# A change to a kernel

A Trainium2 kernel in raw Bass. Each change is traced through the code before it is run; then its result is given, and at the end why.

## The inputs

From the reference program:

~~~python
kernel_name = 'mk_conv_seq_d4_conv_nchw128_r2_a26876'
~~~

The reference program's inputs, by name, type and shape:

~~~text
x: float32 [4, 64, 32, 32]
L0_conv_w1: float32 [64, 64]
L0_conv_b1: float32 [64]
L0_conv_w2: float32 [64, 64]
L0_conv_b2: float32 [64]
L0_conv_w3: float32 [64, 64]
L0_conv_b3: float32 [64]
L0_conv_wd1: float32 [64, 64]
L0_conv_bd1: float32 [64]
L0_conv_wd2: float32 [64, 64]
L0_conv_bd2: float32 [64]
L0_conv_alpha: float32 []
L1_conv_w1: float32 [64, 64, 3, 3]
L1_conv_alpha1: float32 [1]
L1_conv_gamma1: float32 [64]
L1_conv_beta1: float32 [64]
L1_conv_w2: float32 [64, 64, 3, 3]
L1_conv_alpha2: float32 [1]
L1_conv_gamma2: float32 [64]
L1_conv_beta2: float32 [64]
L2_conv_w1: float32 [64, 64, 3, 3]
L2_conv_w2: float32 [64, 64, 3, 3]
L2_conv_gamma1: float32 [64]
L2_conv_beta1: float32 [64]
L2_conv_mean1: float32 [64]
L2_conv_var1: float32 [64]
L2_conv_gamma2: float32 [64]
L2_conv_beta2: float32 [64]
L2_conv_mean2: float32 [64]
L2_conv_var2: float32 [64]
L3_conv_w1: float32 [16, 64]
L3_conv_g1: float32 [16]
L3_conv_b1: float32 [16]
L3_conv_x_min: float32 [16, 4]
L3_conv_x_max: float32 [16, 4]
L3_conv_y_min: float32 [16, 4]
L3_conv_y_max: float32 [16, 4]
L3_conv_g2: float32 [64]
L3_conv_b2: float32 [64]
~~~

## The kernel

This version passes the check below. Parts that the changes do not touch are left out, as marked.

~~~python
from contextlib import ExitStack
import concourse.bass as bass
from concourse import mybir
F32 = mybir.dt.float32
BF16 = mybir.dt.bfloat16
ALU = mybir.AluOpType
ACT = mybir.ActivationFunctionType
AX = mybir.AxisListType
NB, C, H, W = 4, 64, 32, 32
S2 = W // 2
HW = H * W
HALF = H * S2
JT = HW // 128
RP = H + 2
PAD = RP * S2
OC, BOX = 16, 4
EPS = 1e-5
MAGIC = 12582912.0
# ... lines 19 to 25 stand in the diff
P_COLS = 326
K_ID, K_AVG2, K_AVG8, K_AVGQ, K_IR, K_IR1, K_JW, K_JW1, K_MASK = 0, 128, 256, 384, 512, 544, 576, 608, 640
K_COLS = 644
# ... lines 29 to 48 stand in the diff
        for t in range(JT):
            uses.append(("S", b * JT + t))
            if b == 0 and t == 0:
                uses.append(("D", 0))
            if b + 1 < NB and t in (b_after(b), c_after(b), D_AFTER):
                uses.append(({b_after(b): "B", c_after(b): "C", D_AFTER: "D"}[t], b + 1))
    return uses
def build(nc, x, wa, wconv, par, cst, out):
# ... lines 57 to 63 left out
    with ExitStack() as ctx:
        def sb(name, shape, dt=F32):
            return ctx.enter_context(nc.sbuf_tensor(name, [128] + shape, dt))
        def sem(name):
            return ctx.enter_context(nc.semaphore(name))
        def sems(name, n):
            return [sem(f"{name}{i}") for i in range(n)]
        parm = sb("parm", [P_COLS])
        consts = sb("consts", [K_COLS])
# ... lines 73 to 79 left out
        rows_w = sb("rows_w", [OC, BOX * H])
# ... lines 81 to 95 left out
        ev_scale = sb("ev_scale", [2])
# ... lines 97 to 107 left out
        h_a = sb("h_a", [1])
        h_b = sb("h_b", [1])
        st2 = sb("st2", [OC, 6])
        f_mean, f_v, f_recip, f_rstd, f_mg, f_mgr = (sb(n, [OC]) for n in (
# ... lines 112 to 114 left out
        f_a = sb("f_a", [OC])
        f_b = sb("f_b", [OC])
        att = ExitStack()
        def sa(name, shape, dt=F32):
            return att.enter_context(nc.sbuf_tensor(name, [128] + shape, dt))
        xd = sa("xd", [NB, HW])
# ... lines 121 to 142 left out
        whalf = sa("whalf", [384])
# ... lines 144 to 154 left out
        x15 = sb("x15", [NB, HALF])
        q_in = sb("q_in", [2, HALF], BF16)
        xi = sb("xi", [NB, HALF], BF16)
        hs = sb("hs", [HALF])
        hblk = sb("hblk", [OC, 128])
        edge_buf = [rows_w[:].rearrange("q o n -> q (o n)")] + [box_t[:, i, :] for i in range(3)]
        xf, fo, ts = (box_t[:, i, :].rearrange("q (o n) -> q o n", o=OC) for i in range(3))
        ps = ctx.enter_context(nc.psum_tensor("ps", [128, 8, 512], F32))
# ... lines 163 to 166 left out
        def main(i, b):
            return parts[:, i, b, 0, S2:S2 + HALF]
        def side(i, b, half, skew):
            place = 2 if i == 2 else half
            q = slice(64 * half, 64 * half + 64)
            to_q = slice(64 * (1 - half), 64 * (1 - half) + 64) if i == 1 else q
            first = 0 if (skew and half) else S2
            o = parts[to_q, place, b, 1, first:first + HALF].rearrange("q (r s) -> q r s", s=S2)
            to, of = (slice(1, S2), slice(0, S2 - 1)) if half else (slice(0, S2 - 1), slice(1, S2))
            def moved(t):
                return t[q].rearrange("q (r s) -> q r s", s=S2)[:, :, of]
            return o[:, :, to], moved
        x_in = sems("x_in", NB)
        x_cast, x_top, x_res, x_mid, x_parts = (sem(n) for n in ("x_cast", "x_top", "x_res", "x_mid", "x_parts"))
        b_hi, b_res, b_mid, b_lo, b_rep = (sem(n) for n in ("b_hi", "b_res", "b_mid", "b_lo", "b_rep"))
        c_hi, c_top, c_res, c_mid, c_lo = (sem(n) for n in ("c_hi", "c_top", "c_res", "c_mid", "c_lo"))
        par_in, wa_in, cst_in, wconv_in = (sem(n) for n in ("par_in", "wa_in", "cst_in", "wconv_in"))
        w_sum, w_fold, w_parts, biases = (sem(n) for n in ("w_sum", "w_fold", "w_parts", "biases"))
        warm_zero, w_half, first_ready, first_act, bhalf_ready = (sem(n) for n in (
            "warm_zero", "w_half", "first_ready", "first_act", "bhalf_ready"))
        wsrc_in, edge_sum, edge_clip = sem("wsrc_in"), sem("edge_sum"), sem("edge_clip")
        act_step, d_done = sem("act_step"), sem("d_done")
        bc_ready, d_ready, s_ready = sem("bc_ready"), sem("d_ready"), sem("s_ready")
        max_ready, rz_ready, dz_ready, pv_done = sem("max_ready"), sem("rz_ready"), sem("dz_ready"), sem("pv_done")
        gen = sems("gen", 3)
        main_done, side_done, r_done = sems("main_done", 3), sems("side_done", 3), sem("r_done")
        conv_done = sems("conv_done", 4)
        wq_ready = sems("wq_ready", 4)
        wq_zero, borders_zero, skew_zero, hblk_zero = (sem(n) for n in (
            "wq_zero", "borders_zero", "skew_zero", "hblk_zero"))
        tanh_done, wmax_part, wmax_done = sem("tanh_done"), sem("wmax_part"), sem("wmax_done")
        rows_ready, cols_ready, cols_placed = sem("rows_ready"), sem("cols_ready"), sem("cols_placed")
        wp_ready, id_ready = sem("wp_ready"), sem("id_ready")
        ev_var, ev_sqrt, ev_ready = sem("ev_var"), sem("ev_sqrt"), sem("ev_ready")
        bn_mv, bn_avg, bn_var, bn_sqrt, bn_ready = (sems(n, 2) for n in (
# ... lines 202 to 212 stand in the diff
        chain = sem("dve_chain")
        pchain = sem("pool_chain")
        stored, f_out_dve = sem("stored"), sem("f_out_dve")
        warm = main(0, 0)
        block = ctx.enter_context(nc.Block())
        @block.sync
        def _(sp):
            sp.dma_start(xd[0:64, 0, :], x[:, 0:HW]).then_inc(x_in[0], 16)
            sp.dma_start(xd[64:128, 0, :], x[:, 0:HW]).then_inc(x_in[0], 16)
            sp.dma_start(consts[:], cst).then_inc(cst_in, 16)
            for b in range(1, NB):
                sp.dma_start(xd[0:64, b, :], x[:, b * HW:(b + 1) * HW]).then_inc(x_in[b], 16)
# ... lines 225 to 232 stand in the diff
        @block.tensor
        def _(pe):
            mm = nc.tensor.matmul
            pe.wait_ge(warm_zero, 1)
            for _ in range(WARM):
                mm(ps[:, 6, :], warm[:, 0:128], warm, start=True, stop=True)
            def project_first(kind):
                o = slot((kind, 0))
# ... lines 241 to 247 stand in the diff
                        pe.wait_ge(first_act, 2 * (n - 2))
                    elif uses[n - 3][0] == "D":
                        pe.wait_ge(d_done, by_dve[n - 3])
                    else:
                        pe.wait_ge(act_step, by_act[n - 3])
            def project(n, kind, b):
# ... lines 254 to 261 left out
                if kind == "D":
                    if b == 0:
                        pe.wait_ge(w_half, 3)
                    for t in range(JT):
                        cols = slice(128 * t, 128 * t + 128)
                        v = o[:, 64 * t:64 * t + 64]
                        if b < PLAIN:
                            last = mm(v, xd[:, b, cols], whalf[:, 320:384], start=True, stop=True)
# ... lines 270 to 272 left out
                        last = mm(v, x13[:, b - PLAIN, cols], w31[:, 320:384], start=False, stop=True)
                    last.then_inc(d_ready, 1)
                    return
                w0 = 0 if kind == "B" else 128
                for h in range(2):
                    cols = slice(512 * h, 512 * h + 512)
                    if b < PLAIN:
                        last = mm(o[:, cols], whalf[:, w0:w0 + 128], xd[:, b, cols], start=True, stop=True)
# ... lines 281 to 283 left out
                    last = mm(o[:, cols], w31[:, w0:w0 + 128], x13[:, b - PLAIN, cols], start=False, stop=True)
                last.then_inc(bc_ready, 1)
            def scores(n, g):
# ... lines 287 to 294 left out
                if g < DIRECT:
                    for h in range(2):
                        cols = slice(512 * h, 512 * h + 512)
                        last = mm(slot(("S", g))[:, cols], bhalf[:, 128 * g:128 * g + 128], c32[:, cols],
                                  start=True, stop=True)
                    last.then_inc(s_ready, 1)
# ... lines 301 to 303 left out
                for w, m in ((b11, c12), (b22, c12), (b31, c13)):
                    for h in range(2):
                        last = mm(o[:, 512 * h:512 * h + 512], w[:, b % 2, j], m[:, b % 2, 512 * h:512 * h + 512],
                                  start=w is b11, stop=w is b31)
                last.then_inc(s_ready, 1)
            def values(g):
# ... lines 310 to 321 left out
                for p in range(2):
                    last = mm(y[64 * p:64 * p + 64, :], dz[:, g % 4, :], probs[:, g % 3, 512 * p:512 * p + 512],
                              start=False, stop=t == JT - 1)
                last.then_inc(pv_done, 1)
# ... lines 326 to 331 left out
            mm(ps[:, 7, 64:128], b3b[0:64, :], wsp[0:64, 256:320], start=True, stop=True).then_inc(w_fold, 1)
# ... lines 333 to 341 left out
            def convolve(k, b, i):
                bank = ps[:, BANKS[k % 2][b], :]
                nbw = 3 if k < 2 else 2
                last_part = 2 if k < 3 else 0
                n = NB * k + b
                if k == 3:
                    pe.wait_ge(q_ready, 3 * (b + 1))
                else:
                    pe.wait_ge(main_done[i], n + 1)
                for kh in range(3):
                    mm(bank, wq[:, k, kh, :], parts[:, i, b, 0, S2 * kh:S2 * kh + HALF],
                       start=i == 0 and kh == 0, stop=False)
                if i == 1:
                    pe.wait_ge(side_done[0], 2 * (n + 1))
                    pe.wait_ge(side_done[1], 2 * (n + 1))
                    for kh in range(nbw):
                        for half in range(2):
                            o = slice(64 * (1 - half), 64 * (1 - half) + 64)
                            mm(bank[o], wside[:, k, kh, half, :], parts[:, half, b, 1, S2 * kh:S2 * kh + HALF],
                               start=False, stop=False)
                elif i == last_part:
                    if k < 3:
                        pe.wait_ge(side_done[2], 2 * (n + 1))
                    for kh in range(nbw):
                        last = mm(bank, wq[:, k, 3 + kh, :], parts[:, 2, b, 1, S2 * kh:S2 * kh + HALF],
                                  start=False, stop=kh == nbw - 1)
                if i == last_part:
                    last.then_inc(conv_done[k], 1)
            def keep_busy(n, bank):
                for _ in range(n):
                    mm(ps[:, bank, :], ident_bf[:], wq[:, 0, 0:4, :].rearrange("q a n -> q (a n)"),
# ... lines 373 to 383 stand in the diff
            pe.wait_ge(gen[0], NB - 1)
            convolve(0, 0, 0)
            convolve(0, 0, 1)
            values(NB * JT - 2)
            convolve(0, 0, 2)
            values(NB * JT - 1)
            pe.wait_ge(act_step, act_after[("S", NB * JT - 1)])
            for b in range(1, NB):
# ... lines 392 to 409 stand in the diff
                col = xi[:, b, :].rearrange("q (r s) -> q r s", s=S2)[:, :, s]
                pick = ident_bf[:].rearrange("q (p o x) -> q p o x", p=2, x=BOX)
                for x_ in range(BOX):
                    last = mm(ps[32 * x_:32 * x_ + 32, BANKS[1][b], 32 * s:32 * s + 32], col, pick[:, :, :, x_],
                              start=True, stop=True)
                return last
            def bottleneck(b):
                pe.wait_ge(xi_ready, b + 1)
                for i in range(3):
                    last = mm(ps[32 * b:32 * b + 32, H_BANK, :], wp[:, i, :], xi[:, b, :], start=i == 0, stop=i == 2)
                return last
            def residuals(b, h):
                for s in range(8 * h, 8 * h + 8):
                    last = residual(b, s)
                last.then_inc(xt_ready, 1)
# ... lines 425 to 427 left out
            convolve(3, 3, 0)
# ... lines 429 to 431 left out
            keep_busy(5, BANKS[0][3])
# ... lines 433 to 436 left out
            mm(ps[:, AVG_BANK, 0:2], consts[:, K_AVG8:K_AVG8 + 128], hmv[:], start=True, stop=True).then_inc(h_avg, 1)
            keep_busy(3, BANKS[0][3])
            pe.wait_ge(h_var, 1)
            mm(ps[:, HT_BANK, 0:1], consts[:, K_AVG8:K_AVG8 + 128], h_v[:], start=True, stop=True).then_inc(h_vavg, 1)
            residuals(2, 0)
            residuals(2, 1)
# ... lines 443 to 449 stand in the diff
            keep_busy(2, BANKS[0][3])
            pe.wait_ge(hblk_act, 2)
            pe.wait_ge(hblk_dve, 2)
            pe.wait_ge(rows_ready, 1)
            pe.wait_ge(cols_placed, NB)
# ... lines 455 to 461 stand in the diff
                pe.wait_ge(ts_act, g + 1)
                for o in range(4 * g, 4 * g + 4):
                    for x_ in range(BOX):
                        last = mm(ps[32 * x_:32 * x_ + 32, BANKS[0][g], 128 * (o % 4):128 * (o % 4) + 128],
                                  ts[:, o, 32 * x_:32 * x_ + 32],
                                  cols_blk[:, BOX * o + x_].rearrange("q b j -> q (b j)"), start=True, stop=True)
                last.then_inc(f_ready, 1)
# ... lines 469 to 479 left out
            mm(means, avg, st2[:, :, 4], start=False, stop=True).then_inc(f_avg, 1)
# ... lines 481 to 484 left out
            mm(variances, avg, f_sq[:, :, 1], start=False, stop=True).then_inc(f_vavg, 1)
        @block.scalar
        def _(act):
            act.dma_start(wsp[:, 0:256], wa[:, 0:256]).then_inc(wa_in, 16)
            act.dma_start(parm[:], par).then_inc(par_in, 16)
            act.dma_start(wsrc[:], wa[:, 256:512]).then_inc(wsrc_in, 16)
            def run(o, i, f, **kw):
                return nc.scalar.activation(o, i, f, **kw)
            def x_first(b):
                act.wait_ge(x_in[b], 32)
                run(x13[:, b - PLAIN, :], xd[:, b, :], ACT.Copy).then_inc(x_cast, 1)
            def first_out(kind, h):
                cols = slice(512 * h, 512 * h + 512)
                act.wait_ge(first_ready, 1 + h + 2 * (kind == "B"))
                o = slot((kind, 0))[:, cols]
                if kind == "C":
                    act.wait_ge(biases, 2)
                    run(c32[:, cols], o, ACT.Identity, bias=nb2[:], scale=-1.0).then_inc(first_act, 1)
                else:
                    run(b32[:, cols], o, ACT.Identity, bias=parm[:, P_B1:P_B1 + 1]).then_inc(first_act, 1)
            def b_out(b):
                act.wait_ge(b_res, b)
                act.wait_ge(bc_ready, 2 * b - 1)
                run(b32[:], slot(("B", b)), ACT.Identity, bias=parm[:, P_B1:P_B1 + 1]).then_inc(act_step, 1)
                act.wait_ge(act_step, act_after[("B", b)])
                run(b11[:, b % 2, :], b32[:], ACT.Copy).then_inc(b_hi, 1)
            def b_repeat(b):
                run(b31[64:128, b % 2, :], b32[64:128, :], ACT.Copy).then_inc(b_rep, 1)
            def c_out(b):
                act.wait_ge(c_res, b)
                act.wait_ge(bc_ready, 2 * b)
                run(c32[:], slot(("C", b)), ACT.Identity, bias=nb2[:], scale=-1.0).then_inc(act_step, 1)
# ... lines 517 to 539 left out
            run(c12[0:64, 0, :], c32[0:64, :], ACT.Copy).then_inc(c_top, 1)
            run(b11[:, 0, :], b32[:], ACT.Copy).then_inc(b_hi, 1)
            run(b31[64:128, 0, :], b32[64:128, :], ACT.Copy).then_inc(b_rep, 1)
            for kind, i in uses:
# ... lines 544 to 559 left out
                if i == NB * JT - 3:
                    act.wait_ge(wconv_in, 16)
                    run(wraw[:, 2:4, 0:512], wraw[:, 2:4, 0:512], ACT.Tanh).then_inc(tanh_done, 1)
            block0_out(NB - 1)
            act.wait_ge(ev_var, 1)
            run(ev_rstd[:], ev_var_r[:], ACT.Sqrt).then_inc(ev_sqrt, 1)
            act.wait_ge(bn_var[0], 1)
            run(bn_rstd[:, 0:1], bn_recip[:, 0:1], ACT.Sqrt).then_inc(bn_sqrt[0], 1)
            act.wait_ge(bn_ready[0], 2)
            for b in range(NB):
                image_out(1, b, ps[:, BANKS[0][b], :], ACT.Relu, bias=bn_b[:, 0:1], scale=bn_a[:, 0:1])
            act.wait_ge(cols_ready, 1)
            for b in range(NB):
                run(cols_blk[:, :, b, :], box_t[:, 2, :].rearrange("q (k j) -> q k j", j=W), ACT.Copy,
                    scale=consts[:, K_MASK + b:K_MASK + b + 1]).then_inc(cols_placed, 1)
            act.wait_ge(bn_var[1], 1)
            run(bn_rstd[:, 1:2], bn_recip[:, 1:2], ACT.Sqrt).then_inc(bn_sqrt[1], 1)
            act.wait_ge(bn_ready[1], 2)
            act.wait_ge(ev_ready, 1)
            def inner(b):
                act.wait_ge(conv_done[2], b + 1)
                if b < 2:
                    act.wait_ge(gen[2], b + 3)
                else:
# ... lines 584 to 618 stand in the diff
            for q in range(2):
                rows = slice(32 * q, 32 * q + 32)
                run(hblk[rows, :, rows], ps[rows, HT_BANK, :].rearrange("q (m o) -> q o m", o=OC), ACT.Copy)\
                    .then_inc(hblk_act, 1)
            x_out(3)
            for g in range(4):
                rows_out(g)
            act.wait_ge(f_ve, 1)
# ... lines 627 to 633 stand in the diff
        def _(dve):
            V = nc.vector
            links = [0]
            def link(ins):
                links[0] += 1
                ins.then_inc(chain, 1)
                dve.wait_ge(chain, links[0])
            V.memset(warm, 0.0).then_inc(warm_zero, 1)
            images = parts[:].rearrange("q i b a n -> q (i b a) n")
            shadows = parts[:, :, :, 1, :].rearrange("q i b (r s) -> q i b r s", s=S2)
            dve.wait_ge(warm_zero, 1)
            link(V.memset(images[:, :, 0:S2], 0.0))
            link(V.memset(images[:, :, PAD - S2:PAD], 0.0))
            link(V.memset(shadows[:, 0, :, :, S2 - 1], 0.0))
# ... lines 648 to 651 left out
            V.tensor_scalar(whalf[:, 0:256], wsp[:, 0:256], 0.5, None, ALU.mult).then_inc(w_half, 1)
            dve.wait_ge(par_in, 16)
            V.tensor_scalar(nb2[:], parm[:, P_B2:P_B2 + 1], -1.0, None, ALU.mult).then_inc(biases, 1)
            V.tensor_tensor(bd[:], parm[:, P_BD1:P_BD1 + 1], parm[:, P_BD2:P_BD2 + 1], ALU.add).then_inc(biases, 1)
            V.tensor_copy(b3b, parm[:, P_B3:P_B3 + 1].to_broadcast([128, 128])).then_inc(w_sum, 1)
            dve.wait_ge(wsrc_in, 16)
            V.tensor_tensor(wsp[:, 256:320], wsrc[:, 128:192], wsrc[:, 192:256], ALU.add).then_inc(w_sum, 1)
            dve.wait_ge(w_sum, 2)
            V.tensor_scalar(whalf[:, 256:320], wsp[:, 256:320], 0.5, None, ALU.mult).then_inc(w_half, 1)
            def x_top_copy(b):
                dve.wait_ge(x_in[b], 32)
                V.tensor_copy(x12[0:64, b - PLAIN, :], xd[0:64, b, :]).then_inc(x_top, 1)
# ... lines 664 to 666 left out
            def weight_parts():
# ... lines 668 to 671 left out
                V.tensor_scalar(whalf[:, 320:384], wsp[:, 320:384], 0.5, None, ALU.mult).then_inc(w_half, 1)
# ... lines 673 to 708 left out
            def side_copies(k, b, i):
                dve.wait_ge(main_done[i], NB * k + b + 1)
                for half in range(2):
                    o, moved = side(i, b, half, k == 2)
                    V.tensor_copy(o, moved(main(i, b))).then_inc(side_done[i], 1)
# ... lines 714 to 765 left out
            def tanh_weights(k):
                n = NA + 128
                w = wtmp[:, k - 2, 0:n]
                dve.wait_ge(wq_ready[k - 2], 5)
                link(V.tensor_scalar(w, wraw[:, k, 0:n], wden[:, k - 2:k - 1], 0.5, ALU.mult, ALU.add))
                link(V.tensor_scalar(w, w, LEVELS, MAGIC, ALU.mult, ALU.add))
                V.tensor_scalar(wq[:, k, 0:3, :], w[:, 0:NA].rearrange("q (a n) -> q a n", n=128), MAGIC,
                                LEVELS / 2, ALU.subtract, ALU.subtract).then_inc(wq_ready[k], 3)
                for o, i in place_b(k, w, 2):
                    V.tensor_scalar(o, i, MAGIC, LEVELS / 2, ALU.subtract, ALU.subtract).then_inc(wq_ready[k], 1)
                dve.wait_ge(wq_ready[k], 5)
                V.memset(wq[0:64, k, 0, 64:128], 0.0).then_inc(wq_ready[k], 1)
                V.memset(wq[64:128, k, 2, 0:64], 0.0).then_inc(wq_ready[k], 1)
                if k == 2:
                    side_weights(k)
# ... lines 781 to 784 left out
            def half_of_b():
                dve.wait_ge(first_act, 3)
                V.tensor_scalar(bhalf[:], b32[:, 0:128 * DIRECT], 0.5, None, ALU.mult).then_inc(bhalf_ready, 1)
# ... lines 788 to 790 left out
            for kind, i in uses:
# ... lines 792 to 802 left out
                if i == 1:
                    b_middle(0)
                if b + 1 < NB:
                    if t == c_after(b) + 1:
# ... lines 807 to 813 stand in the diff
                        x_top_copy(b + 2)
                    elif t == (6 if b == 0 else 1):
                        x_middle(b + 2)
                if b >= 1:
                    if t == 5:
                        side_copies(0, b - 1, 0)
# ... lines 820 to 843 left out
            def normalisation(k):
# ... lines 845 to 855 left out
                V.tensor_tensor(bn_a[:, c], bn_rstd[:, c], lsq_gain[:, c], ALU.mult).then_inc(bn_ready[k], 1)
                V.scalar_tensor_tensor(bn_b[:, c], bn_mg[:, c], bn_rstd[:, c], parm[:, P_L1B + k:P_L1B + k + 1],
                                       ALU.mult, ALU.add).then_inc(bn_ready[k], 1)
                dve.wait_ge(bn_ready[k], 2)
            def inner_normalisation():
                eg, eb, em = (parm[:, p:p + 2] for p in (P_L2G, P_L2B, P_L2M))
                dve.wait_ge(ev_sqrt, 1)
                link(V.tensor_tensor(ev_gain[:], ev_rstd[:], eg, ALU.mult))
                link(V.tensor_tensor(ev_shift[:], em, ev_gain[:], ALU.mult))
                link(V.tensor_tensor(ev_add[:], eb, ev_shift[:], ALU.subtract))
                link(V.tensor_scalar(ev_bias[:], ev_add[:], LEVELS, None, ALU.mult))
                link(V.tensor_scalar(ev_scale[:, 0:1], ev_gain[:, 0:1], 2.0, None, ALU.mult))
                V.tensor_scalar(ev_scale[:, 1:2], ev_gain[:, 1:2], 2.0 / LEVELS, None, ALU.mult).then_inc(ev_ready, 1)
                dve.wait_ge(ev_ready, 1)
# ... lines 870 to 877 stand in the diff
                split_residual(1, b)
# ... lines 879 to 889 stand in the diff
            V.memset(shadows[:, 1, :, RP - 2, :], 0.0).then_inc(skew_zero, 1)
            V.memset(shadows[64:128, 2, :, RP - 2, :], 0.0).then_inc(skew_zero, 1)
            normalisation(1)
            def add_residual(b):
                if b >= 2:
                    dve.wait_ge(gen[2], b - 1)
                V.scalar_tensor_tensor(tmp[:, b % 2, :], ps[:, BANKS[1][b], :], bn_a[:, 1:2], y1[:, b, :],
                                       ALU.mult, ALU.add).then_inc(sum_ready, 1)
            def round_inner(b):
                v = tmp[:, b % 2, :]
                dve.wait_ge(q_relu, b + 1)
                V.tensor_scalar(q_in[:, b % 2, :], v, MAGIC, MAGIC, ALU.add, ALU.subtract).then_inc(q_int, 1)
                dve.wait_ge(q_int, b + 1)
                v = q_in[:, b % 2, :]
                V.tensor_scalar(main(0, b), v, LEVELS, None, ALU.min).then_inc(q_ready, 1)
                for half in range(2):
                    o, moved = side(2, b, half, True)
                    V.tensor_scalar(o, moved(v), LEVELS, None, ALU.min).then_inc(q_ready, 1)
            def outer(b):
# ... lines 909 to 915 stand in the diff
                split_residual(2, b)
                split_second(2, b)
            add_residual(0)
# ... lines 919 to 922 left out
            add_residual(3)
            split_two(2)
            round_inner(0)
# ... lines 926 to 932 stand in the diff
            outer(2)
            outer(3)
            dve.wait_ge(h_raw, 1)
            link(V.bn_stats(hst[:], ps[:, H_BANK, :]))
# ... lines 937 to 939 left out
            link(V.tensor_tensor(h_dev[:], hmv[:, 0:1], ps[:, AVG_BANK, 0:1], ALU.subtract))
            V.scalar_tensor_tensor(h_v[:], h_dev[:], h_dev[:], hmv[:, 1:2], ALU.mult, ALU.add).then_inc(h_var, 1)
            link(V.tensor_scalar(h_gain[:], parm[:, P_G1:P_G1 + 1], 1.0 / LEVELS, None, ALU.mult))
            link(V.scalar_tensor_tensor(h_mg[:], ps[:, AVG_BANK, 0:1], -1.0, h_gain[:], ALU.mult, ALU.mult))
            dve.wait_ge(h_vavg, 1)
            link(V.tensor_scalar(h_ve_t[:], ps[:, HT_BANK, 0:1], LEVELS ** -2, EPS, ALU.mult, ALU.add))
            V.reciprocal(h_recip[:], h_ve_t[:]).then_inc(h_ve, 1)
            dve.wait_ge(h_sqrt, 1)
            V.tensor_tensor(h_a[:], h_rstd[:], h_gain[:], ALU.mult).then_inc(h_ab, 1)
# ... lines 949 to 956 left out
            for o in range(OC):
                if o % 4 == 0:
                    dve.wait_ge(f_ready, o // 4 + 1)
                last = V.bn_stats(st2[:, o, :], ps[:, BANKS[0][o // 4], 128 * (o % 4):128 * (o % 4) + 128])
            last.then_inc(f_stat, 1)
            dve.wait_ge(f_avg, 1)
            dve.wait_ge(f_stat, 1)
            link(V.tensor_copy(f_mean[:], ps[:, BANKS[1][0], 0:OC]))
            link(V.tensor_tensor(f_dev[:], st2[:, :, 1:5:3], f_mean[:].unsqueeze(2).to_broadcast([128, OC, 2]),
                                 ALU.subtract))
            V.scalar_tensor_tensor(f_sq[:], f_dev[:], 64.0, f_dev[:], ALU.mult, ALU.mult).then_inc(f_sqr, 1)
            link(V.scalar_tensor_tensor(f_mg[:], f_mean[:], -1.0, parm[:, P_G2:P_G2 + OC], ALU.mult, ALU.mult))
            dve.wait_ge(f_vavg, 1)
            link(V.tensor_scalar(f_v[:], ps[:, BANKS[1][1], 0:OC], 1.0 / 64, EPS, ALU.mult, ALU.add))
# ... lines 971 to 987 stand in the diff
            G = nc.gpsimd
            links = [0]
            def link(ins):
                links[0] += 1
                ins.then_inc(pchain, 1)
                pool.wait_ge(pchain, links[0])
# ... lines 994 to 996 left out
            G.tensor_copy(ident_bf[:], consts[:, K_ID:K_ID + 128]).then_inc(id_ready, 1)
            pool.wait_ge(id_ready, 1)
            def x_residual(b):
                pool.wait_ge(x_cast, b - PLAIN + 1)
                G.tensor_tensor(rx[64:128, :], xd[64:128, b, :], x13[64:128, b - PLAIN, :], ALU.subtract)\
# ... lines 1002 to 1017 left out
            def c_residual(b):
                pool.wait_ge(c_hi, b + 1)
                G.tensor_tensor(rc[64:128, :], c32[64:128, :], c13[64:128, b % 2, :], ALU.subtract)\
                    .then_inc(c_res, 1)
                pool.wait_ge(c_res, b + 1)
# ... lines 1023 to 1027 left out
            def third_part(k, b):
                n = NB * k + b
                pool.wait_ge(main_done[1], n + 1)
                G.tensor_tensor(main(2, b), res[:, b % 2, :], main(1, b), ALU.subtract).then_inc(main_done[2], 1)
                pool.wait_ge(main_done[2], n + 1)
                for half in range(2 if gpsimd_sides(k, b) else 0):
                    o, moved = side(2, b, half, k == 2)
                    G.tensor_tensor(o, moved(res[:, b % 2, :]), moved(main(1, b)), ALU.subtract)\
                        .then_inc(side_done[2], 1)
                    pool.wait_ge(side_done[2], 2 * n + 1 + half)
# ... lines 1038 to 1043 left out
            c_residual(0)
# ... lines 1045 to 1048 left out
            w1 = parm[:, P_W1:P_W1 + OC]
# ... lines 1050 to 1052 left out
            link(G.tensor_copy(w1p[:, 1, :], w1f[:]))
            link(G.tensor_tensor(w1p[:, 2, :], w1f[:], w1p[:, 1, :], ALU.subtract))
            link(G.tensor_copy(wp[0:64, :, 0:OC], w1p[0:64]))
            G.tensor_copy(wp[64:128, :, OC:2 * OC], w1p[64:128]).then_inc(wp_ready, 1)
# ... lines 1057 to 1064 stand in the diff
            b_residual(2)
            x_third(3)
            b_third(2)
            c_residual(2)
# ... lines 1069 to 1072 left out
            c_residual(3)
# ... lines 1074 to 1091 left out
            G.memset(hblk[:], 0.0).then_inc(hblk_zero, 1)
# ... lines 1093 to 1113 left out
def kernel(**inputs):
# ... lines 1115 to 1128 left out
    main = [[(kh, col[i, o]) for kh in range(3) for o in range(2)] for i in range(2)]
# ... lines 1130 to 1137 left out
    cols = [column(a["L0_conv_" + n], 2) for n in ("b1", "b2", "b3", "bd1", "bd2")]
# ... lines 1139 to 1156 left out
~~~

## The check

Each version is built for the chip and then run in the instruction-level simulator with its race detector on. The run must end, and the outputs must be finite and agree with the reference within bounds. A version can fail by a data race, a semaphore race, a deadlock, NaN or inf, wrong values, a read of memory that it has not written, or a refusal by the build. The simulator fills memory that was never written with NaN and refuses most reads of bytes that still belong to an earlier tile. The race detector takes semaphore waits and drains, with what follows from them, as order. Queue order serves between TensorE's matmuls and transposes, except in the row-tile case below; on another engine it does not order a compute instruction's write after an earlier compute instruction's read, whatever the distance. It also counts as data races, when nothing orders them, two engines on one PSUM bank and 32-partition quadrant, reads included; two matmuls from different row tiles of one tiling mode into one bank and quadrant; and two Pool instructions in which different Q7 cores both read or both write the same 16 partitions, the cores being counted from each operand's start partition. A wait on an engine's compute instruction covers its earlier compute instructions. Most reads of SBUF or PSUM bytes last written under another tensor's name are refused, padding included.

## Change 1, to the kernel above

~~~diff
--- before.py
+++ after.py
@@ -19,7 +19,6 @@
 QN, QP = -4.0, 3.0
 LEVELS = 15.0
 LSQ_G = float((C * C * 9 * QP) ** -0.5)
-MEAN_N = NB * HW
 (P_B1, P_B2, P_B3, P_BD1, P_BD2, P_ALPHA, P_LA, P_L1G, P_L1B, P_L2G, P_L2B, P_L2M, P_L2V, P_G1, P_BT1,
  P_G2, P_BT2, P_XMAX, P_XMIN, P_YMAX, P_YMIN, P_W1) = (
     0, 1, 2, 3, 4, 5, 6, 8, 10, 12, 14, 16, 18, 20, 21, 22, 38, 54, 118, 182, 246, 310)
@@ -29,20 +28,22 @@
 WA_COLS = 512
 NA, NBW = 384, 192
 WARM = 10
-RELU_ACT = 3
-DIRECT = 4
-B_AFTER, D_AFTER = 0, 5
+RELU_DVE = (0, 8)
+DIRECT = 3
+D_AFTER = 5
 PLAIN = 2
 H_BANK, HT_BANK, AVG_BANK = 6, 4, 5
 BANKS = ((6, 4, 5, 0), (7, 1, 2, 3))
-T_BANKS = (7, 1, 2, 3)
+ORDER_1 = ((0, 0), (1, 0), (0, 1), (1, 1), (0, 2), (2, 0), (2, 1), (1, 2), (3, 0), (3, 1), (2, 2), (3, 2))
+ORDER_2 = ((2, 0, 0), (2, 0, 1), (2, 1, 0), (2, 0, 2), (2, 1, 1), (2, 2, 0), (2, 2, 1), (2, 1, 2), (2, 3, 0),
+           (3, 0, 0), (2, 2, 2), (2, 3, 1), (3, 1, 0), (2, 3, 2))
 LAG = 2
 def c_after(b):
-    return DIRECT - 1 if b == 0 else 2
+    return DIRECT if b == 0 else 2
 def gpsimd_sides(k, b):
-    return k != 1 and b < NB - 1
+    return (k == 0 and b < NB - 1) or (k == 2 and b < 2)
 def b_after(b):
-    return 1 if b == 0 else B_AFTER
+    return 1 if b == 0 else 0
 def attention_uses():
     uses = [("C", 0), ("B", 0)]
     for b in range(NB):
@@ -202,11 +203,11 @@
             "bn_mv", "bn_avg", "bn_var", "bn_sqrt", "bn_ready"))
         sum_ready = sem("sum_ready")
         q_relu, q_int, q_ready = sem("q_relu"), sem("q_int"), sem("q_ready")
-        x15_ready, o_sum, o_clip, xi_ready = sem("x15_ready"), sem("o_sum"), sem("o_clip"), sem("xi_ready")
+        x15_ready, xi_ready = sem("x15_ready"), sem("xi_ready")
         h_raw, h_mv, h_avg, h_var, h_vavg, h_ve, h_sqrt, h_ab, h_ready = (sem(n) for n in (
             "h_raw", "h_mv", "h_avg", "h_var", "h_vavg", "h_ve", "h_sqrt", "h_ab", "h_ready"))
         tr_ready, hblk_act, hblk_dve = sem("tr_ready"), sem("hblk_act"), sem("hblk_dve")
-        t_ready, ts_act, ts_dve, f_ready = sem("t_ready"), sem("ts_act"), sem("ts_dve"), sem("f_ready")
+        t_ready, ts_act, f_ready = sem("t_ready"), sem("ts_act"), sem("f_ready")
         xt_ready, xf_ready = sem("xt_ready"), sem("xf_ready")
         f_stat, f_avg, f_sqr, f_vavg, f_ve, f_sqrt, f_bias, f_scale, f_add, f_out = (sem(n) for n in (
             "f_stat", "f_avg", "f_sqr", "f_vavg", "f_ve", "f_sqrt", "f_bias", "f_scale", "f_add", "f_out"))
@@ -225,8 +226,9 @@
                 sp.dma_start(xd[64:128, b, :], x[:, b * HW:(b + 1) * HW]).then_inc(x_in[b], 16)
             sp.dma_start(wraw[:].rearrange("q k n -> q (k n)"), wconv).then_inc(wconv_in, 16)
             for g in range(4):
-                sp.wait_ge(f_out, RELU_ACT * (g + 1))
-                sp.wait_ge(f_out_dve, (4 - RELU_ACT) * (g + 1))
+                by_dve_relu = sum(o < 4 * (g + 1) for o in RELU_DVE)
+                sp.wait_ge(f_out, 4 * (g + 1) - by_dve_relu)
+                sp.wait_ge(f_out_dve, by_dve_relu)
                 sp.dma_start(out[:, 512 * g:512 * (g + 1)],
                              fo[:, 4 * g:4 * g + 4, :].rearrange("q o n -> q (o n)")).then_inc(stored, 16)
             sp.wait_ge(stored, 64)
@@ -241,7 +243,8 @@
                 w0 = 0 if kind == "B" else 128
                 for h in range(2):
                     cols = slice(512 * h, 512 * h + 512)
-                    mm(o[:, cols], whalf[:, w0:w0 + 128], xd[:, 0, cols], start=True, stop=True).then_inc(first_ready, 1)
+                    mm(o[:, cols], whalf[:, w0:w0 + 128], xd[:, 0, cols], start=True, stop=True)\
+                        .then_inc(first_ready, 1)
             def wait_slot(n):
                 if n >= 3:
                     if n < 5:
@@ -373,11 +376,11 @@
                        start=True, stop=True)
             def average(k):
                 spare = BANKS[1 - k][3]
-                keep_busy((5, 6)[k], spare)
+                keep_busy(4, spare)
                 pe.wait_ge(bn_mv[k], 1)
                 mm(ps[:, BANKS[1 - k][0], 0:2], consts[:, K_AVG2:K_AVG2 + 128], mv[:, k, :],
                    start=True, stop=True).then_inc(bn_avg[k], 1)
-                keep_busy((10, 13)[k], spare)
+                keep_busy((9, 15)[k], spare)
             pe.wait_ge(wq_ready[0], 9)
             pe.wait_ge(borders_zero, 1)
             pe.wait_ge(id_ready, 1)
@@ -392,18 +395,15 @@
                 for i in range(3):
                     convolve(0, b, i)
             average(0)
-            turns = ((0, 0), (0, 1), (1, 0), (0, 2), (1, 1), (2, 0), (1, 2), (2, 1), (3, 0), (2, 2), (3, 1), (3, 2))
             pe.wait_ge(wq_ready[1], 9)
-            for b, i in turns:
+            for b, i in ORDER_1:
                 convolve(1, b, i)
             average(1)
             pe.wait_ge(wq_ready[2], 11)
             pe.wait_ge(wq_ready[3], 7)
             pe.wait_ge(skew_zero, 2)
-            for b, i in turns:
-                convolve(2, b, i)
-                if (b, i) in ((3, 0), (3, 1)):
-                    convolve(3, i, 0)
+            for k, b, i in ORDER_2:
+                convolve(k, b, i)
             pe.wait_ge(wp_ready, 1)
             pe.wait_ge(id_ready, 1)
             def residual(b, s):
@@ -443,7 +443,8 @@
             keep_busy(3, BANKS[0][3])
             pe.wait_ge(h_ready, 1)
             for sq in range(4):
-                last = mm(ps[:, HT_BANK, 128 * sq:128 * sq + 128], hs[:, 128 * sq:128 * sq + 128], consts[:, K_ID:K_ID + 128], start=True, stop=True)
+                cols = slice(128 * sq, 128 * sq + 128)
+                last = mm(ps[:, HT_BANK, cols], hs[:, cols], consts[:, K_ID:K_ID + 128], start=True, stop=True)
             last.then_inc(tr_ready, 1)
             residuals(3, 0)
             residuals(3, 1)
@@ -455,7 +456,7 @@
             def box_rows(g):
                 pe.wait_ge(xf_ready, g + 1)
                 for o in range(4 * g, 4 * g + 4):
-                    last = mm(ps[:, T_BANKS[g], 128 * (o % 4):128 * (o % 4) + 128], hblk[:, o, :], rows_w[:, o, :],
+                    last = mm(ps[:, BANKS[1][g], 128 * (o % 4):128 * (o % 4) + 128], hblk[:, o, :], rows_w[:, o, :],
                               start=True, stop=True)
                 last.then_inc(t_ready, 1)
             def box_columns(g):
@@ -584,35 +585,51 @@
                     act.wait_ge(q_ready, 3 * (b - 1))
                 run(tmp[:, b % 2, :], ps[:, BANKS[0][b], :], ACT.Relu, bias=ev_bias[:, 0:1], scale=ev_scale[:, 0:1])\
                     .then_inc(q_relu, 1)
-            for b in range(NB):
+            def outer_out(b):
                 act.wait_ge(sum_ready, b + 1)
                 image_out(2, b, tmp[:, b % 2, :], ACT.Relu, bias=bn_b[:, 1:2])
                 act.wait_ge(main_done[0], 2 * NB + b + 1)
                 for half in range(2):
                     o, moved = side(0, b, half, True)
                     run(o, moved(main(0, b)), ACT.Copy).then_inc(side_done[0], 1)
-                if b == NB - 2:
-                    inner(0)
+            def third_sides(b):
+                act.wait_ge(main_done[2], 2 * NB + b + 1)
+                for half in range(2):
+                    o, moved = side(2, b, half, True)
+                    run(o, moved(main(2, b)), ACT.Copy).then_inc(side_done[2], 1)
+            def scaled(b):
                 act.wait_ge(gen[2], b + 1)
                 run(x15[:, b, :], y3[:, b, :], ACT.Identity, bias=ev_bias[:, 1:2], scale=LEVELS)\
                     .then_inc(x15_ready, 1)
-            for b in range(1, NB):
-                inner(b)
+            outer_out(0)
+            outer_out(1)
+            outer_out(2)
+            scaled(0)
+            inner(0)
+            outer_out(3)
+            scaled(1)
+            scaled(2)
+            third_sides(2)
+            inner(1)
+            scaled(3)
+            third_sides(3)
+            inner(2)
+            inner(3)
             def x_out(b):
                 act.wait_ge(xt_ready, 2 * (b + 1))
                 run(xf[:, :, 32 * b:32 * b + 32], ps[:, BANKS[1][b], :].rearrange("q (j o) -> q o j", o=OC), ACT.Copy,
                     scale=1.0 / LEVELS).then_inc(xf_ready, 1)
             def rows_out(g):
                 act.wait_ge(t_ready, g + 1)
-                run(ts[:, 4 * g:4 * g + 4, :].rearrange("q o n -> q (o n)"), ps[:, T_BANKS[g], :], ACT.Copy)\
+                run(ts[:, 4 * g:4 * g + 4, :].rearrange("q o n -> q (o n)"), ps[:, BANKS[1][g], :], ACT.Copy)\
                     .then_inc(ts_act, 1)
             x_out(0)
             x_out(1)
             act.wait_ge(h_ve, 1)
             run(h_rstd[:], h_recip[:], ACT.Sqrt).then_inc(h_sqrt, 1)
             act.wait_ge(h_ab, 2)
-            run(hs[:].rearrange("q (s r) -> q r s", r=H), ps[:, H_BANK, :].rearrange("q (r s) -> q r s", s=S2), ACT.Relu,
-                bias=h_b[:], scale=h_a[:]).then_inc(h_ready, 1)
+            run(hs[:].rearrange("q (s r) -> q r s", r=H), ps[:, H_BANK, :].rearrange("q (r s) -> q r s", s=S2),
+                ACT.Relu, bias=h_b[:], scale=h_a[:]).then_inc(h_ready, 1)
             x_out(2)
             act.wait_ge(hblk_zero, 1)
             act.wait_ge(tr_ready, 1)
@@ -627,7 +644,7 @@
             run(f_rstd[:], f_recip[:], ACT.Sqrt).then_inc(f_sqrt, 1)
             act.wait_ge(f_bias, 1)
             for o in range(OC):
-                if o % 4 < RELU_ACT:
+                if o not in RELU_DVE:
                     act.wait_ge(f_add, o + 1)
                     run(fo[:, o, :], fo[:, o, :], ACT.Relu, bias=f_b[:, o:o + 1]).then_inc(f_out, 1)
         @block.vector
@@ -807,7 +824,7 @@
                         c_first(b + 1)
                     if t == (3 if b == 0 else 2):
                         b_middle(b + 1)
-                    if t == c_after(b) + 3:
+                    if t == (5 if b == 0 else c_after(b) + 3):
                         c_middle(b + 1)
                 if b + 2 < NB:
                     if t == (5 if b == 0 else 0):
@@ -870,8 +887,10 @@
             def link_stats(k, b):
                 dve.wait_ge(conv_done[k], b + 1)
                 link(V.bn_stats(st[:, k, b, :], ps[:, BANKS[k][b], :]))
-            for b in range(NB):
+            for b in range(NB - 1):
                 link_stats(0, b)
+            inner_normalisation()
+            link_stats(0, 3)
             normalisation(0)
             for b in range(NB):
                 side_copies(1, b, 0)
@@ -879,11 +898,9 @@
                 split_second(1, b)
                 if b:
                     side_copies(1, b - 1, 2)
-                if b == 1:
-                    inner_normalisation()
             side_copies(1, NB - 1, 2)
+            tanh_weights(3)
             link_stats(1, 0)
-            tanh_weights(3)
             link_stats(1, 1)
             link_stats(1, 2)
             link_stats(1, 3)
@@ -909,7 +926,8 @@
                 v = tmpo[:, b % 2, :]
                 dve.wait_ge(conv_done[3], b + 1)
                 dve.wait_ge(x15_ready, b + 1)
-                link(V.scalar_tensor_tensor(v, ps[:, BANKS[1][b], :], ev_scale[:, 1:2], x15[:, b, :], ALU.mult, ALU.add))
+                link(V.scalar_tensor_tensor(v, ps[:, BANKS[1][b], :], ev_scale[:, 1:2], x15[:, b, :],
+                                            ALU.mult, ALU.add))
                 link(V.tensor_scalar(xi[:, b, :], v, MAGIC, MAGIC, ALU.add, ALU.subtract))
                 V.tensor_scalar(xi[:, b, :], xi[:, b, :], 0.0, LEVELS, ALU.max, ALU.min).then_inc(xi_ready, 1)
             def split_two(b):
@@ -926,7 +944,6 @@
             split_two(3)
             round_inner(1)
             outer(0)
-            side_copies(2, NB - 1, 2)
             round_inner(2)
             outer(1)
             round_inner(3)
@@ -971,17 +988,18 @@
             V.reciprocal(f_recip[:], f_v[:]).then_inc(f_ve, 1)
             dve.wait_ge(f_sqrt, 1)
             V.tensor_tensor(f_a[:], f_rstd[:], parm[:, P_G2:P_G2 + OC], ALU.mult).then_inc(f_scale, 1)
-            link(V.tensor_tensor(f_mgr[:], f_mg[:], f_rstd[:], ALU.mult))
-            V.tensor_tensor(f_b[:], f_mgr[:], parm[:, P_BT2:P_BT2 + OC], ALU.add).then_inc(f_bias, 1)
-            dve.wait_ge(f_scale, 1)
-            dve.wait_ge(f_bias, 1)
+            V.tensor_tensor(f_mgr[:], f_mg[:], f_rstd[:], ALU.mult).then_inc(f_scale, 1)
+            dve.wait_ge(f_scale, 2)
             dve.wait_ge(xf_ready, NB)
             for o in range(OC):
-                V.scalar_tensor_tensor(fo[:, o, :], ps[:, BANKS[0][o // 4], 128 * (o % 4):128 * (o % 4) + 128], f_a[:, o:o + 1],
-                                       xf[:, o, :], ALU.mult, ALU.add).then_inc(f_add, 1)
-                if o % 4 >= RELU_ACT:
-                    dve.wait_ge(f_add, o + 1)
-                    V.tensor_scalar(fo[:, o, :], fo[:, o, :], f_b[:, o:o + 1], 0.0, ALU.add, ALU.max)\
+                V.scalar_tensor_tensor(fo[:, o, :], ps[:, BANKS[0][o // 4], 128 * (o % 4):128 * (o % 4) + 128],
+                                       f_a[:, o:o + 1], xf[:, o, :], ALU.mult, ALU.add).then_inc(f_add, 1)
+                if o == 0:
+                    V.tensor_tensor(f_b[:], f_mgr[:], parm[:, P_BT2:P_BT2 + OC], ALU.add).then_inc(f_bias, 1)
+                if o - 1 in RELU_DVE:
+                    dve.wait_ge(f_bias, 1)
+                    dve.wait_ge(f_add, o)
+                    V.tensor_scalar(fo[:, o - 1, :], fo[:, o - 1, :], f_b[:, o - 1:o], 0.0, ALU.add, ALU.max)\
                         .then_inc(f_out_dve, 1)
         @block.gpsimd
         def _(pool):
@@ -1057,8 +1075,8 @@
             pool.wait_ge(wp_ready, 1)
             b_residual(1)
             b_third(1)
+            c_residual(1)
             x_residual(2)
-            c_residual(1)
             c_third(1)
             x_third(2)
             x_residual(3)
~~~

### Trace

1. The hunks in order.
 - Constants: `MEAN_N`, `RELU_ACT`, `B_AFTER`, `T_BANKS` go. `DIRECT` 4→3. `c_after(0)` is `DIRECT`, still 3. `RELU_DVE = (0, 8)`. `ORDER_1` and `ORDER_2` are new. `gpsimd_sides` drops (2,2).
 - Semaphores `o_sum`, `o_clip`, `ts_dve` go.
 - SP: thresholds on `f_out`, `f_out_dve`.
 - PE: `keep_busy` counts, convolution orders, line wraps, `BANKS[1][g]` for `T_BANKS[g]`.
 - ACT: loop unrolled into `outer_out`, `scaled`, `inner`, plus new `third_sides` (`side_done[2]`). The final Relu is chosen by `RELU_DVE`.
 - DVE: `c_middle(1)` at t=5, `inner_normalisation` earlier, `tanh_weights(3)` earlier, `side_copies(2, 3, 2)` removed, tail on `f_scale`, `f_bias`, `f_add`.
 - Pool: `c_residual(1)` before `x_residual(2)`.

2. Names. `T_BANKS` was (7,1,2,3), equal to `BANKS[1]`, so the banks are unchanged. Every printed use of the deleted names is replaced.

3. `DIRECT` = 3. `attention_uses` for b=0 still places B, C, D after t = 1, 3, 5, so the slot list is unchanged. `half_of_b` fills `bhalf[:]` from `b32[:, 0:384]`, and direct scores g = 0..2 read columns up to 384. The declaration of `bhalf` is left out. Score g=3 now takes the split path and needs image 0's `b11`, `b22`, `b31`, `c12`, `c13`. Can that deadlock? S3 is use n=7 and its slot wait concerns use 4 (S1). `b_middle(0)` runs on DVE at `i == 1`, before DVE reaches S3. The place of `c_middle(0)` and the PE waits in `scores` are left out. C(1) is still projected after S3, so `c32` is overwritten no earlier than before.

4. `c_middle(1)` at t=5 instead of 6. `c_first(1)` is at t=4. Pool now runs `b_third(1)`, `c_residual(1)`, `x_residual(2)`, `c_third(1)`. The c residual no longer sits behind `x_residual(2)`, whose `x_cast` comes from ACT. `b_middle(1)` at t=3 feeds `b_third(1)` first. `rx` and `rc` are separate tensors, so the swap creates no overlap. `x_middle(2)` at t=6 wants `x_residual(2)`, which follows a residual needing only earlier work. No cycle in the printed lines.

5. `inner_normalisation` before `link_stats(0, 3)`. It waits `ev_sqrt`, which ACT issues after `block0_out(3)` and `ev_var`. Previously ACT also had to pass `ev_var` before the Sqrt that `normalisation(0)` needs. The producer of `ev_var` is left out. `block0_out(3)` needs the last attention values, which PE issues before `convolve(0, 1, 0)`; those do not depend on DVE's statistics. `ev_bias` and `ev_scale` are written before `ev_ready`, and ACT waits for that. `link` counts in program order, so its thresholds follow the move.

6. `tanh_weights(3)` crosses only `link_stats(1, 0)`, which writes `st[:, 1, 0]`. `wq[:, 3]` is first read after `wq_ready[3]` reaches 7: 3 + 2 + 2.

7. `ORDER_1` holds all twelve pairs, each image in order i = 0, 1, 2; image b keeps bank `BANKS[1][b]`, so interleaving starts no second group in one bank. The inputs come from ACT, DVE and Pool work that never waits on these matmuls. `ORDER_2` swaps only (2,1,2) and (2,2,1) against the former order. The `keep_busy` banks are the same, 3 and 0.

8. `third_sides(b)`, b = 2, 3. It waits `main_done[2]` ≥ 11 and 12, then reads `main(2, b)`, which is exactly what Pool wrote. Pool's former side result was the same bf16 difference. Destination: `side(2, b, half, True)`, with the same skew as before. Older readers of those bytes are `convolve(1, b, 2)`; `conv_done[1]` → `link_stats` → `bn_ready[1]` → ACT orders them. The row-32 memset precedes `bn_ready[1]` too.

9. Count of `side_done[2]`: 16 after k=1, Pool takes it to 18 and 20, each followed by a Pool wait. Pool's `main_done[2]` = 11 follows the wait for 20, so ACT's 21, 22 cannot fill an earlier threshold; 23, 24 follow on ACT. PE waits 18, 20, 22, 24. DVE's later `round_inner(2)` and `(3)` overwrite these shadows after `q_relu` ≥ 3 and 4, whose `inner` calls follow both `third_sides` and `conv_done[2]`. No race.

10. Deadlock walk.
 - `inner(0)` needs `gen[2]` ≥ 3, given by `outer_out(2)`, and `conv_done[2]` ≥ 1; PE gets there with images 0 and 1 only.
 - `round_inner(0)` follows `split_two(2)`, whose image is already out. `split_two(3)` needs `outer_out(3)`, and `add_residual(3)` is earlier on DVE.
 - `inner(1)` sits behind `third_sides(2)`: Pool needs `main_done[1]` = 11 from `split_two(2)`. Its `conv_done[2]` ≥ 2 needs (2,2,1), also supplied.
 - `outer(0)` needs (3,0,0), after (2,3,0) and `q_ready` 3: both available. `x15_ready` 1 is from `scaled(0)`.
 - `inner(2)` sits behind `third_sides(3)`, fed by `split_two(3)`, and needs (2,2,2), fed by `side_done[2]` = 22.
 - `outer(1)` needs (3,1,0) after (2,3,1), with `q_ready` 6. `inner(3)` needs (2,3,2), with 24.
 Every wait is fed. DVE lines 919 to 922 are left out.

11. `tmp` reuse: `inner(0)` writes half 0 after `gen[2]` ≥ 3, `inner(1)` half 1 after `gen[2]` ≥ 4, later ones after `q_ready` 3 and 6. The same conditions guard the same readers.

12. Tail. `f_a` and `f_mgr` raise `f_scale` to 2, and DVE waits for 2. `f_b` is issued after o=0 and raises `f_bias`, which ACT awaits before its Relus. DVE's Relu of 0 comes at o=1 with `f_add` ≥ 1, that of 8 at o=9 with `f_add` ≥ 9; both cover the tile. ACT waits `f_add` ≥ o+1. SP thresholds: `f_out` 3, 7, 10, 14 and `f_out_dve` 1, 1, 2, 2. ACT's skips at 0 and 8 give exactly those totals. Can a store leave early? Both counters close that.

13. Weighing. No printed line gives a fault. The riskiest new access is ACT's write of image 2 and 3 shadows, closed by `act.wait_ge(main_done[2], 2 * NB + b + 1)` and by the `q_relu` order afterwards. What remains are unseen lines: the readiness of image 0's c parts for score 3, the `bhalf` declaration, and the producer of `ev_var`. The forecast is a pass.

Verdict before the run: it passes the check (chance of passing: 83 in 100).

### Result

The version passed the check.

## Why change 1 passed

A near version deadlocked:

~~~text
DeadlockException: Deadlock detected!
simulate(): machine quiescent with 10 timeline(s) still parked — deadlock:
  Core 0: DVE waits for PE, PE waits for DVE.
  Core 0: DVE is stuck at I-1656 (TensorReduce, kernel.py:799): s_ready (Sem139) is 1 and must be >= 2. PE I-125 (Matmult, kernel.py:307) would add 1, but comes 9 instructions after I-116, where PE is stuck; 30 more instructions would add to it.
  Core 0: PE is stuck at I-116 (EventSemaphore, just after kernel.py:270): b_mid (Sem111) is 0 and must be >= 1. DVE I-1663 (TensorCopy, kernel.py:683) would add 1, but comes 4 instructions after I-1656, where DVE is stuck; 3 more instructions would add to it.
[cut]
~~~

From that version to this one (the hunks that bear on the fault; 16 others are left out):

~~~diff
--- before.py
+++ after.py
@@ -31,17 +30,19 @@
 WARM = 10
 RELU_DVE = (0, 8)
-DIRECT = 1
-B_AFTER, D_AFTER = 0, 5
+DIRECT = 3
+D_AFTER = 5
 PLAIN = 2
 H_BANK, HT_BANK, AVG_BANK = 6, 4, 5
 BANKS = ((6, 4, 5, 0), (7, 1, 2, 3))
-T_BANKS = (7, 1, 2, 3)
+ORDER_1 = ((0, 0), (1, 0), (0, 1), (1, 1), (0, 2), (2, 0), (2, 1), (1, 2), (3, 0), (3, 1), (2, 2), (3, 2))
+ORDER_2 = ((2, 0, 0), (2, 0, 1), (2, 1, 0), (2, 0, 2), (2, 1, 1), (2, 2, 0), (2, 2, 1), (2, 1, 2), (2, 3, 0),
+           (3, 0, 0), (2, 2, 2), (2, 3, 1), (3, 1, 0), (2, 3, 2))
 LAG = 2
 def c_after(b):
-    return 3 if b == 0 else 2
+    return DIRECT if b == 0 else 2
 def gpsimd_sides(k, b):
-    return k != 1 and b < NB - 1
+    return (k == 0 and b < NB - 1) or (k == 2 and b < 2)
 def b_after(b):
-    return 1 if b == 0 else B_AFTER
+    return 1 if b == 0 else 0
 def attention_uses():
     uses = [("C", 0), ("B", 0)]
~~~

The place most likely to break is the first score on the split path. `if g < DIRECT:` sends the early scores through `bhalf`. Later ones multiply the split parts, and in the near version PE waited there for `b_mid` ≥ 1. DVE supplies that in program order, under `if i == 1:` with `b_middle(0)`. By the message, this comes behind a TensorReduce that needs `s_ready` ≥ 2.

With `DIRECT = 1`, score 1 is already split. PE I-116 waits for `b_mid`, which DVE raises only after I-1656. I-1656 waits for the second `s_ready`, which PE would give at I-125, behind I-116. Each engine issues in order, so the cycle is closed whatever the timing. The pair is named by the message, and the rule follows from the code's own order.

With `DIRECT = 3`, scores 0, 1 and 2 raise `s_ready` to 3 without any `b_mid` wait in front of them. DVE passes its wait for 2 and issues `b_middle(0)`, and score 3 then finds its parts. The value 4 in the kernel before the change had the same protection with one more direct score. `c_after(0)` stays 3, so the list of uses does not move.

On a chip. No chip run of this version is shown, and a pass in the simulator leaves that open.

The trace in hindsight. The forecast was right. Step 3 decided it: it asked whether the first split score could deadlock and closed that with `b_middle(0)` at `i == 1`, ahead of score 3. The recount agrees: S3 is use 7 and its slot wait looks at use 4; `side_done[2]` runs 16, 18, 20, 22, 24; `f_out` thresholds are 3, 7, 10, 14 and `f_out_dve` 1, 1, 2, 2. Steps 3, 5 and 10 rested partly on left-out lines: the `bhalf` size, the place of `c_middle(0)` and the PE waits in `scores`, the producer of `ev_var`, and DVE lines in the last phase. The pass settles these doubts for the checker; the near version's message also shows the `b_mid` wait in PE's stream.

To carry over. When a constant such as `DIRECT` moves the first iteration that needs a producer's output, check that the producing engine can issue it before any wait on that same iteration: here `b_middle(0)` follows the wait for the second score, so at least two scores must be direct.
